# A change to a kernel

A Trainium2 kernel in raw Bass. Each change is traced through the code before it is run; then its result is given, and at the end why.

## The inputs

From the reference program:

~~~python
kernel_name = 'mk_cond_resid_d2_seqx_r8_5a005d'
~~~

The reference program's inputs, by name, type and shape:

~~~text
x: float32 [16, 128, 256]
cond_2048: float32 [16, 256]
L0_cond_W_ih: float32 [256, 768]
L0_cond_W_hh: float32 [256, 768]
L0_cond_b_ih: float32 [768]
L0_cond_b_hh: float32 [768]
L1_cond_ada_w: float32 [256, 1536]
L1_cond_ada_b: float32 [1536]
L1_cond_qkv_w: float32 [256, 6144]
L1_cond_qkv_b: float32 [6144]
L1_cond_out_w: float32 [2048, 256]
L1_cond_out_b: float32 [256]
L1_cond_ffn_w1: float32 [256, 1024]
L1_cond_ffn_b1: float32 [1024]
L1_cond_ffn_w2: float32 [1024, 256]
L1_cond_ffn_b2: float32 [256]
~~~

## The kernel

This version passes the check below. Parts that the changes do not touch are left out, as marked.

~~~python
import concourse.bass as bass
from concourse import mybir
from contextlib import ExitStack
import math
P = 128
B, T, D = 16, 128, 256
KD = D // P
GATES = 3 * D
GM = GATES // P
H, DH = 16, 128
INNER = H * DH
MLP = 4 * D
FM = MLP // P
ADA = 6 * D // P
QUAD = 4
NG = B // QUAD
N = QUAD * T
BS = 8
NBL = T // BS
GB = KD * B
assert BS * B == P
EPS = 1e-6
SCALE = DH ** -0.5
WCOLS = (3 * INNER * KD + H * D + KD * MLP + FM * D)
PB = 4
PC = WCOLS // (NBL * PB)
assert PC * PB * NBL == WCOLS
GK = 32 + 2 * GM
QKV_PIECES = -(-3 * INNER * KD // PC)
HEADS = NG * H
AHEAD = (0, 14)
NA = len(AHEAD)
ITEMS = NA * NBL
WHOLE = [d for d in range(HEADS) if d % H not in AHEAD]
SLOTS = [(which, head) for head in AHEAD for which in range(2)]
SLOTS += [(which, head) for which in range(3) for head in range(H) if (which, head) not in SLOTS]
AHEAD_PIECES = -(-2 * NA * KD * DH // PC)
LAG = 3
TILES = NG * FM
HALF = N // 2
ROWS_AT, BACK_AT = 13, 17
FORWARD, BACK, HIGH = {5: 0, 6: 1}, {10: 0, 11: 1}, {12: 0, 13: 1}
ROW_TILES = {1: (0, 0), 2: (0, 1), 4: (1, 0), 5: (1, 1)}
ADA_AT = 3
STATS, CENTRE, MODULATE = {6: 0, 7: 1}, {9: 0, 10: 1}, {11: 0, 12: 1}
VAR = 8
BI, BH, BA, BQ = 0, GM, 2 * GM, 2 * GM + ADA
BV = BQ + 2 * H
BO = BQ + 3 * H
B1 = BO + KD
B2 = B1 + FM
NB = B2 + KD
SH1, SC1, G1, SH2, SC2, G2 = (i * KD for i in range(6))
def build(nc, x, cols_in, gate_rows, W_ih, W_hh, ada_a, ada_r, ada_b, weights, out):
    f32, f16 = mybir.dt.float32, mybir.dt.float16
    ALU, ACT, AX = mybir.AluOpType, mybir.ActivationFunctionType, mybir.AxisListType
    ctx = ExitStack()
    with ctx:
        def sb(name, shape, dt=f32, scope=ctx):
            return scope.enter_context(nc.sbuf_tensor(name, shape, dt))
        def sem(name):
            return ctx.enter_context(nc.semaphore(name))
# ... lines 63 to 72 left out
        y_lo = sb("y_lo", [P, KD, B, T], f16)
        qk_hi = sb("qk_hi", [P, NA, 2, B, T], f16)
        qk_lo = sb("qk_lo", [P, NA, 2, B, T], f16)
        nhalf = sb("nhalf", [P, 8])
        spare = sb("spare", [P, 8])
# ... lines 78 to 113 left out
        st6 = sb("st6", [P, QUAD, 6])
        part = sb("part", [P, 3, QUAD])
        mean = sb("mean", [P, QUAD])
        msq = sb("msq", [P, QUAD])
# ... lines 118 to 144 left out
        bank = [ctx.enter_context(nc.psum_tensor(f"bank{i}", [P, 512], f32)) for i in range(8)]
        wih32, whh32 = (w32[:, i * KD * GATES:(i + 1) * KD * GATES].rearrange("p (k c) -> p k c", k=KD) for i in range(2))
        adar = w32[:, 0:KD * 4 * D].rearrange("p (k c) -> p k c", k=KD)
        bT = small[:, 0:NB]
        cond_row = small[:, NB:NB + GB]
        condT = cond_row.rearrange("p (k b) -> p k b", k=KD)
        condR = small[:, NB + GB:NB + GB + GB * BS].rearrange("p (k r) -> p k r", k=KD)
        AT_O = KD * 3 * INNER
# ... lines 153 to 158 left out
        def sems(names):
            return [sem(n) for n in names.split()]
# ... lines 161 to 170 left out
        (r_mm, hn_mm, z_mm, r_ok, z_ok, n_ok, npre_ok, u_ok, hhi_ok, h32_ok, hlo_ok) = sems(
            "r_mm hn_mm z_mm r_ok z_ok n_ok npre_ok u_ok hhi_ok h32_ok hlo_ok")
        xt_hi, xt_lo, xp_lo, qk_mm, qk_h, qk_l = sems("xt_hi xt_lo xp_lo qk_mm qk_h qk_l")
        xr_ok, lb_T, lb_st, lb_ag, lb_ve, lb_r, lb_a, lb_b, lb_B, lb_hi, lb_lo = sems(
            "xr_ok lb_T lb_st lb_ag lb_ve lb_r lb_a lb_b lb_B lb_hi lb_lo")
# ... lines 176 to 192 left out
        flat_prob = prob[:, :, :].rearrange("p j t -> p (j t)")
        def ahead_bank(e, n, part):
            ps = bank[4] if n < NBL - 1 else bank[6 + e]
            return ps[:, 2 * P + part * P:2 * P + (part + 1) * P].rearrange("p (b t) -> p b t", b=B)
        def whole_before(d):
            return sum(w < d for w in WHOLE)
        def up_bank(t):
            return bank[4 if t == 2 else t % 2]
        def by_block(ap):
            return ap.rearrange("p j (n t) -> p j n t", t=BS)
        @block.sync
        def _(sp):
            def load_x(n):
                sp.dma_start(x32[:, n % 4, :, :], x[n, :, :, :]).then_inc(x_in[n % 4], 16)
            def load_pieces(r):
                sp.dma_start(stage[:, r % 2, :], weights[:, r * PB * PC:(r + 1) * PB * PC]).then_inc(stage_in[r % 2], 16)
# ... lines 209 to 230 left out
            def turn(d):
                for half_ok, src, dst in ((p_h, p_hi, pT_hi), (p_l, p_lo, pT_lo)):
                    sp.wait_ge(half_ok, d + 1)
                    if d > 0:
                        sp.wait_ge(a_mm, d)
                    sp.dma_start_transpose(dst[:, :, :], src[:, :]).then_inc(p_turn, 16)
# ... lines 237 to 248 left out
        def _(pool):
# ... lines 250 to 260 left out
            pick_n = pick[:, 2 * GB:4 * GB].rearrange("p (m b s) -> p m b s", b=B, s=2)
            for i, at in enumerate((GM + 4, 4)):
                nc.gpsimd.tensor_copy(pick_n[:, :, :, i], sel[:, at:at + 2].unsqueeze(2).broadcast_to([GK, 2, B])
                                      ).then_inc(pick_ok, 1)
            pool.wait_ge(selrz_ok, 1)
            nc.gpsimd.tensor_copy(pick[:, 0:2 * GB].rearrange("p (m b) -> p m b", b=B),
                                  selrz[:, :].unsqueeze(2).broadcast_to([GK, 4, B])).then_inc(pick_ok, 1)
            def piece_low(j, t1):
                pool.wait_ge(piece_hi, j + 1)
                pool.wait_ge(hlo_ok, t1 + 1)
                r, i = j // PB, j % PB
                gtt(w_lo[:, j * PC:(j + 1) * PC], stage[:, r % 2, i * PC:(i + 1) * PC], w_hi[:, j * PC:(j + 1) * PC], sub
                    ).then_inc(piece_lo, 1)
            def rows_rstd(n):
                pool.wait_ge(lb_ve, n + 1)
                gtt(rsb[:, :], veb[:, :], nhalf[:, 0:1], ALU.pow).then_inc(lb_r, 1)
            def x_low(n):
                pool.wait_ge(xt_hi, n + 1)
                gtt(xb_lo[:, n % 2, :, :], x32[:, n % 4, :, :], xb_hi[:, n % 2, :, :], sub).then_inc(xp_lo, 1)
# ... lines 280 to 296 left out
            def norm_rstd(g):
                pool.wait_ge(ln_ve, g + 1)
                gtt(rstd[:, :], veps[:, :], nhalf[:, 0:QUAD], ALU.pow).then_inc(ln_rstd, 1)
            def norm_low(g):
                pool.wait_ge(ln_hi, 2 * g + 2)
                quad = slice(g * QUAD, (g + 1) * QUAD)
                gtt(y_lo[:, :, quad, :].rearrange("p k j t -> p j k t"), yf[:, :, :, :],
                    y_hi[:, :, quad, :].rearrange("p k j t -> p j k t"), sub).then_inc(ln_lo, 1)
            def sum_rest(g):
                quad = slice(g * QUAD, (g + 1) * QUAD)
                pool.wait_ge(o_res, KD * (g + 1))
                for k in range(KD):
                    gtt(xr_v[:, k, quad, :, :], xr_v[:, k, quad, :, :],
                        by_block(gb2[:, k, quad].unsqueeze(2).broadcast_to([P, QUAD, T])), add).then_inc(rest_a, 1)
                pool.wait_ge(rest_a, g * KD + KD)
                for k in range(KD):
                    op = gtt(xr_v[:, k, quad, :, :], xr_v[:, k, quad, :, :], by_block(xr2[:, k, quad, :]), add)
                op.then_inc(rest_ok, 1)
# ... lines 315 to 322 left out
        def _(pe):
            def product(ps, w, a, start, stop):
                mm = nc.tensor.matmul
                mm(ps, w[0], a[0], start=start, stop=False, skip_group_check=True)
                mm(ps, w[1], a[0], start=False, stop=False, skip_group_check=True)
                return mm(ps, w[0], a[1], start=False, stop=stop, skip_group_check=True)
            def x_bias(n):
                for ps, at, width in ((r_bank, 0, GB), (z_bank, GB, GB), (n_bank, 2 * GB, 2 * GB)):
                    nc.tensor.matmul(ps[n % 2][:, 0:BS * width], gpair[:, :],
                                     pick[:, at:at + width].unsqueeze(1).broadcast_to([GK, BS, width]), start=True,
                                     stop=False, skip_group_check=True)
            def gate_cols(n, m):
                c = slice(m % 2 * B, (m % 2 + 1) * B)
                return (r_cols[n % 2][:, :, c], z_cols[n % 2][:, :, c], n_cols[n % 2][:, :, c, 1])[m // 2]
            def x_products(n, order):
                for m, k, i in order:
                    w, a = ((wih_hi, xb_hi), (wih_lo, xb_hi), (wih_hi, xb_lo))[i]
                    nc.tensor.matmul(gate_cols(n, m), w[:, k, m * P:(m + 1) * P], a[:, n % 2, k, :], start=False,
                                     stop=False, skip_group_check=True)
            def rows_T(n):
                pe.wait_ge(xr_ok, 2 * (n + 1))
                for k in range(KD):
                    mm = nc.tensor.transpose(row_ps[:, k * P:(k + 1) * P], xr[:, k, n, :], ident[:, :])
                mm.then_inc(lb_T, 1)
            def rows_back(n):
                pe.wait_ge(lb_b, n + 1)
                for k in range(KD):
                    mm = nc.tensor.transpose(back_ps[:, k, :], rb[:, k * P:(k + 1) * P], ident[:, :])
                mm.then_inc(lb_B, 1)
            def row_modulation(half, k):
                mm = nc.tensor.matmul(bank[5 - half][:, 0:D], condR[:, k, :],
                                      adaw[:, k, half * D:(half + 1) * D], start=(k == 0), stop=(k == KD - 1))
                if k == KD - 1:
                    mm.then_inc(rows_mm, 1)
            def modulation(m):
                for k in range(KD):
                    mm = nc.tensor.matmul(bank[4][:, m * B:(m + 1) * B], adar[:, k, (m - G1) * P:(m - G1 + 1) * P],
                                          condT[:, k, :], start=(k == 0), stop=(k == KD - 1))
                if m == ADA - 1:
                    mm.then_inc(ada_mm, 1)
# ... lines 363 to 373 left out
            def tall_parts(order, which, t):
                n = SLOTS.index((which, WHOLE[0]))
                ps = bank[which][:, :].rearrange("p (j t) -> p j t", j=QUAD)[:, :, t]
                for k, i in order:
                    w, y = ((wq_hi, y_hi), (wq_lo, y_hi), (wq_hi, y_lo))[i]
                    mm = nc.tensor.matmul(ps, w[:, n, k, :], y[:, k, 0:QUAD, t], start=t.start == 0 and (k, i) == (0, 0),
                                          stop=(k, i) == (KD - 1, 2), skip_group_check=True)
                return mm
            def ahead(e, n, part):
                if part == 0:
                    pe.wait_ge(lb_lo, n + 1)
                    if n < NBL - 1 and NA * n + e > 0:
                        pe.wait_ge(qk_l, NA * n + e)
                w = SLOTS.index((part, AHEAD[e]))
                t = slice(n * BS, (n + 1) * BS)
                for k in range(KD):
                    mm = product(ahead_bank(e, n, part), (wq_hi[:, w, k, :], wq_lo[:, w, k, :]),
                                 (y_hi[:, k, :, t], y_lo[:, k, :, t]), k == 0, k == KD - 1)
                if part == 1:
                    mm.then_inc(qk_mm, 1)
            tall_rest = [(k, i) for k in range(KD) for i in range(3)]
            tall_at = {1: (0, 3), 2: (3, 4), 3: (4, 5), 4: (5, 8), 5: (8, 9), 6: (9, 12)}
            def gru_step(r, s):
                t1 = r * BS + (s + 1)
                rows = [(m, k, half) for m in range(2) for k in range(KD) for half in (whh_hi, whh_lo)]
                def high(m0, part=slice(None)):
                    for m, k, half in rows[part]:
                        w = slice((m0 + m) * P, (m0 + m + 1) * P)
                        nc.tensor.matmul(out(m0 + m), half[:, k, w], h_hi[:, k * B:(k + 1) * B, 1], start=False,
                                         stop=False, skip_group_check=True)
                def low(m0):
                    for m in range(2):
                        for k in range(KD):
                            mm = nc.tensor.matmul(out(m0 + m), whh_hi[:, k, (m0 + m) * P:(m0 + m + 1) * P],
                                                  h_lo[:, k * B:(k + 1) * B], start=False, stop=k == KD - 1,
                                                  skip_group_check=True)
                    return mm
                def out(m):
                    c = slice(m % 2 * B, (m % 2 + 1) * B)
                    return (r_cols[r % 2][:, s, c], z_cols[r % 2][:, s, c], n_cols[r % 2][:, s, c, 0])[m // 2]
# ... lines 414 to 425 left out
            for r in range(NBL):
                for s in range(BS):
# ... lines 428 to 443 left out
                    if s == 0 and r > 1:
                        ahead(0, r - 2, 1)
                    elif s in (2, 3) and r > 1 and NA > 1:
                        ahead(1, r - 2, s - 2)
                    elif s == 7 and r > 0:
# ... lines 449 to 464 left out
                    elif G1 <= r - ADA_AT < ADA and s == 6:
                        if r - ADA_AT == G1:
                            pe.wait_ge(rest_in, 16)
                        pe.wait_ge(qk_l, NA * (r - 1))
                        modulation(r - ADA_AT)
            rows_T(NBL - 1)
# ... lines 471 to 474 left out
            rows_back(NBL - 1)
            for part in range(2 * NA - 2):
                ahead(1, NBL - 2, part)
            for part in range(2):
                ahead(0, NBL - 1, part)
            def norm_rows(g):
                pe.wait_ge(o_res, KD * (g + 1))
                pe.wait_ge(ln_y, 2 * g)
                for j in range(QUAD):
                    for k in range(KD):
                        at = (j % 2 * KD + k) * P
                        mm = nc.tensor.transpose(bank[6 + j // 2][:, at:at + P], xr2[:, k, g * QUAD + j, :], ident[:, :])
                    if j % 2:
                        mm.then_inc(ln_T, 1)
            def norm_back(g):
                pe.wait_ge(ln_xn, 2 * g + 2)
                for j in range(QUAD):
                    for k in range(KD):
                        at = (j % 2 * KD + k) * P
                        mm = nc.tensor.transpose(bank[6 + j // 2][:, at:at + P], xn[:, j, k * P:(k + 1) * P], ident[:, :])
                    if j % 2:
                        mm.then_inc(ln_B, 1)
            def pair_rows(g, pair):
                pe.wait_ge(o_res, KD * (g + 1))
                if pair:
                    pe.wait_ge(ln_nat, 2 * g + 1)
                elif g > 0:
                    pe.wait_ge(ln_y, 2 * g)
                for i in range(2 * KD):
                    mm = nc.tensor.transpose(bank[4][:, i * P:(i + 1) * P], xr2[:, i % KD, g * QUAD + 2 * pair + i // KD, :],
                                             ident[:, :])
                mm.then_inc(ln_T, 1)
            def pair_back(g, pair):
                pe.wait_ge(ln_xn, 2 * g + pair + 1)
                if pair:
                    pe.wait_ge(ln_y, 2 * g + 1)
                else:
                    pe.wait_ge(ln_nat, 2 * g + 2)
                for i in range(2 * KD):
                    k = i % KD
                    mm = nc.tensor.transpose(bank[4][:, i * P:(i + 1) * P], xn[:, 2 * pair + i // KD, k * P:(k + 1) * P],
                                             ident[:, :])
                mm.then_inc(ln_B, 1)
            def project_out(d):
                g, head = d // H, d % H
                pe.wait_ge(a_l, d + 1)
                if d == 0:
                    pe.wait_ge(qk_l, ITEMS)
                elif head == 0:
                    pe.wait_ge(o_gated, g)
# ... lines 525 to 530 left out
            def tall(d, which, free, ready):
                g, head = d // H, d % H
                pe.wait_ge(free, whole_before(d))
                w = SLOTS.index((which, head))
                for k in range(KD):
                    mm = product(bank[which][:, :], (wq_hi[:, w, k, :], wq_lo[:, w, k, :]),
                                 (y_hi[:, k, g * QUAD:(g + 1) * QUAD, :], y_lo[:, k, g * QUAD:(g + 1) * QUAD, :]),
                                 k == 0, k == KD - 1)
                mm.then_inc(ready, 1)
            def queries(d):
                tall(d, 0, q_l, q_mm)
            def keys(d):
                tall(d, 1, k_l, k_mm)
            def values(d):
                g, head = d // H, d % H
                if d > 0:
                    pe.wait_ge(v_l, d)
                w = SLOTS.index((2, head))
                for j in range(QUAD):
                    for k in range(KD):
                        mm = product(bank[2][:, j * DH:(j + 1) * DH],
                                     (y_hi[:, k, g * QUAD + j, :], y_lo[:, k, g * QUAD + j, :]),
                                     (wq_hi[:, w, k, :], wq_lo[:, w, k, :]), j == 0 and k == 0, k == KD - 1)
                mm.then_inc(v_mm, 1)
            def scores(d):
                g, head = d // H, d % H
                if head not in AHEAD:
                    pe.wait_ge(q_l, whole_before(d) + 1)
                    pe.wait_ge(k_l, whole_before(d) + 1)
                elif d == 0:
                    pe.wait_ge(qk_l, NA * (NBL - 1) + 1)
                if d > 0:
                    pe.wait_ge(s_exp, d)
                for j in range(QUAD):
                    c = slice(j * T, (j + 1) * T)
                    if head in AHEAD:
                        e, b = AHEAD.index(head), g * QUAD + j
                        q, k = (tuple(half[:, e, part, b, :] for half in (qk_hi, qk_lo)) for part in range(2))
                    else:
                        q, k = (qT_hi[:, c], qT_lo[:, c]), (kT_hi[:, c], kT_lo[:, c])
                    mm = product(bank[3][:, c], q, k, j == 0, True)
                mm.then_inc(s_mm, 1)
            def attend(d):
                pe.wait_ge(p_turn, 32 * (d + 1))
                if d > 0:
                    pe.wait_ge(a_l, d)
                for j in range(QUAD):
                    c = slice(j * T, (j + 1) * T)
                    mm = product(bank[5][:, c], (v_hi[:, d % 3, c], v_lo[:, d % 3, c]),
                                 (pT_hi[:, j, :], pT_lo[:, j, :]), j == 0, True)
                mm.then_inc(a_mm, 1)
            def up(t):
                g, m = t // FM, t % FM
                quad = slice(g * QUAD, (g + 1) * QUAD)
                if m == 0:
                    pe.wait_ge(ln_lo, g + 1)
                if t == 2:
                    pe.wait_ge(ln_y, 2 * (NG - 1))
                elif t > 2:
                    pe.wait_ge(f_gelu, t - 1)
                w = slice(m * P, (m + 1) * P)
                for k in range(KD):
                    mm = product(up_bank(t)[:, :], (w1_hi[:, k, w], w1_lo[:, k, w]),
                                 (y_hi[:, k, quad, :], y_lo[:, k, quad, :]), k == 0, k == KD - 1)
                mm.then_inc(f_up, 1)
            def down(t):
                g, m = t // FM, t % FM
                pe.wait_ge(f_lo, t + 1)
                if m == 0 and g > 1:
                    pe.wait_ge(f_out, (g - 1) * QUAD)
                for k in range(KD):
                    w = slice(k * P, (k + 1) * P)
                    if g < NG - 1:
                        mm = product(bank[2 + g % 2 * 2 + k][:, :], (w2_hi[:, m, w], w2_lo[:, m, w]),
                                     (hid_hi[:, m % 2, :], hid_lo[:, m % 2, :]), m == 0, m == FM - 1)
                    else:
                        for half in range(2):
                            mm = down_half(m, k, half)
                mm.then_inc(f_down, 1)
            def down_half(m, k, half):
                w, c = slice(k * P, (k + 1) * P), slice(half * HALF, (half + 1) * HALF)
                return product(bank[4 + 2 * half + k][:, 0:HALF], (w2_hi[:, m, w], w2_lo[:, m, w]),
                               (hid_hi[:, m % 2, c], hid_lo[:, m % 2, c]), m == 0, m == FM - 1)
            def last_down():
                for half in range(2):
                    pe.wait_ge(f_lo, TILES + half)
                    for k in range(KD):
                        mm = down_half(FM - 1, k, half)
                    mm.then_inc(f_down, 1)
            for d in range(HEADS):
                g, i = d // H, d % H
                if d == 1:
                    pe.wait_ge(piece_lo, NBL * PB)
                late = g > 0 and i == LAG
                if d > WHOLE[0] and i not in AHEAD:
                    keys(d)
                if d >= LAG and not late:
                    project_out(d - LAG)
                values(d)
                if d > 1:
                    attend(d - 2)
                if g > 0 and i in FORWARD:
                    pair_rows(g - 1, FORWARD[i])
                if g > 0 and i in BACK:
                    pair_back(g - 1, BACK[i])
                if d == 0:
                    scores(0)
                    tall_parts(tall_rest, 0, last).then_inc(q_mm, 1)
                    tall_parts(tall_rest, 1, last).then_inc(k_mm, 1)
                    for part in range(2 * NA - 2):
                        ahead(1, NBL - 1, part)
                elif d == HEADS - 1:
                    pe.wait_ge(q_l, len(WHOLE))
                    up(0)
                elif (d + 1) % H not in AHEAD:
                    queries(d + 1)
                if late:
                    project_out(d - LAG)
                if d > 0:
                    scores(d)
            project_out(HEADS - 3)
            up(1)
            attend(HEADS - 2)
            up(2)
            pe.wait_ge(v_l, HEADS)
            pe.wait_ge(s_exp, HEADS)
            down(0)
            project_out(HEADS - 2)
            up(3)
            attend(HEADS - 1)
            down(1)
            project_out(HEADS - 1)
            down(2)
            for t in range(4, TILES):
                up(t)
                down(t - 1)
                if t == ROWS_AT:
                    pe.wait_ge(o_gated, NG)
                    norm_rows(NG - 1)
                elif t == BACK_AT:
                    norm_back(NG - 1)
            last_down()
        @block.scalar
        def _(act):
            copy, ident_f = ACT.Copy, ACT.Identity
            for full, w, landed in ((wih32, W_ih, wih_in), (whh32, W_hh, whh_in)):
                for k in range(KD):
                    act.dma_start(full[:, k, :], w[:, k, :]).then_inc(landed[k], 16)
            def x_high(n):
                act.wait_ge(x_in[n % 4], (n // 4 + 1) * 16)
                nc.scalar.activation(xb_hi[:, n % 2, :, :], x32[:, n % 4, :, :], copy).then_inc(xt_hi, 1)
            def y_high(n):
                act.wait_ge(lb_B, n + 1)
                nc.scalar.activation(y_hi[:, :, :, n * BS:(n + 1) * BS],
                                     back_ps.rearrange("p k (b t) -> p k b t", b=B), copy).then_inc(lb_hi, 1)
            def piece_high(j):
                r, i = j // PB, j % PB
                if i == 0:
                    act.wait_ge(stage_in[r % 2], (r // 2 + 1) * 16)
                nc.scalar.activation(w_hi[:, j * PC:(j + 1) * PC], stage[:, r % 2, i * PC:(i + 1) * PC], copy
                                     ).then_inc(piece_hi, 1)
            def ahead_high(e, n):
                act.wait_ge(qk_mm, NA * n + e + 1)
                t = slice(n * BS, (n + 1) * BS)
                for part in range(2):
                    at = BQ + part * H + AHEAD[e]
                    op = nc.scalar.activation(qk_hi[:, e, part, :, t], ahead_bank(e, n, part), ident_f, bias=bT[:, at:at + 1])
                op.then_inc(qk_h, 1)
            act.wait_ge(zero_ok, 1)
            nc.scalar.activation(zg[:, :], zr[:, :, 0], ACT.Sigmoid).then_inc(table_ok, 1)
            def gate_high(hi, full, landed, done, k):
                act.wait_ge(landed[k], 16)
                for c in halves:
                    nc.scalar.activation(hi[:, k, c], full[:, k, c], copy).then_inc(done, 1)
            x_high(0)
            gate_high(wih_hi, wih32, wih_in, wih_h, 0)
            gate_high(wih_hi, wih32, wih_in, wih_h, 1)
            for k in range(KD):
                gate_high(whh_hi, whh32, whh_in, whh_h, k)
            for r in range(NBL):
                for s in range(BS):
                    t1 = r * BS + (s + 1)
                    act.wait_ge(r_mm, t1)
                    nc.scalar.activation(zr[:, :, 1], r_cols[r % 2][:, s, :], ACT.Sigmoid).then_inc(r_ok, 1)
                    act.wait_ge(z_mm, t1)
                    nc.scalar.activation(zg[:, :], z_cols[r % 2][:, s, :], ACT.Sigmoid).then_inc(z_ok, 1)
                    nc.scalar.activation(zz[:, :, 1], z_cols[r % 2][:, s, :], ACT.Sigmoid, scale=-1.0)
                    act.wait_ge(npre_ok, t1)
                    nc.scalar.activation(nu[:, :, 0], npre[:, :, 1], ACT.Tanh).then_inc(n_ok, 1)
                    if r == 0 and s == 0:
                        x_high(1)
                    if s == 1 and r < NBL - 2:
                        x_high(r + 2)
                    elif s in (2, 4, 6, 7):
                        piece_high(r * PB + (2, 4, 6, 7).index(s))
                    elif s == 5 and r > 0:
                        y_high(r - 1)
                    elif s == 0 and r > 1:
                        ahead_high(0, r - 2)
                    elif s == 3 and r > 1 and NA > 1:
                        ahead_high(1, r - 2)
            nc.scalar.activation(spare[:, :], nhalf[:, :], ACT.Exp)
            ahead_high(0, NBL - 2)
            y_high(NBL - 1)
            if NA > 1:
                ahead_high(1, NBL - 2)
            ahead_high(0, NBL - 1)
            def norm_high(g, half):
                act.wait_ge(ln_y, 2 * g + half + 1)
                two = slice(2 * half, 2 * half + 2)
                b = slice(g * QUAD + 2 * half, g * QUAD + 2 * half + 2)
                nc.scalar.activation(y_hi[:, :, b, :].rearrange("p k j t -> p j k t"), yf[:, two, :, :], copy
                                     ).then_inc(ln_hi, 1)
            def gate_out(g, k, seqs=range(QUAD)):
                act.wait_ge(o_mm, g + 1)
                for j in seqs:
                    b = g * QUAD + j
                    op = nc.scalar.activation(gated[:, k, j, :], bank[6 + k][:, j * T:(j + 1) * T], ident_f,
                                              bias=gbo[:, k, b:b + 1], scale=ada[:, G1 + k, b:b + 1])
                if k == KD - 1 and seqs[-1] == QUAD - 1:
                    op.then_inc(o_gated, 1)
            def norm_copy(g, pair):
                act.wait_ge(ln_T, 2 * g + pair + 1)
                nc.scalar.activation(nat0[:, 2 * pair:2 * pair + 2, :], bank[4][:, :].rearrange("p (j d) -> p j d", j=2),
                                     copy).then_inc(ln_nat, 1)
            def prob_high(d):
                act.wait_ge(s_pn, d + 1)
                if d > 0:
                    act.wait_ge(p_turn, 32 * d)
                nc.scalar.activation(p_hi[:, :], flat_prob, copy).then_inc(p_h, 1)
            def softmax(d):
                act.wait_ge(s_nm, d + 1)
                if d > 0:
                    act.wait_ge(p_l, d)
                for j in range(QUAD):
                    op = nc.scalar.activation(prob[:, j, :], bank[3][:, j * T:(j + 1) * T], ACT.Exp,
                                              bias=nmx[:, j:j + 1], scale=SCALE, accum_out=den[:, j:j + 1])
                op.then_inc(s_exp, 1)
            def query_high(d):
                act.wait_ge(q_mm, whole_before(d) + 1)
                act.wait_ge(s_mm, d)
                nc.scalar.activation(qT_hi[:, :], bank[0][:, :], ident_f,
                                     bias=bT[:, BQ + d % H:BQ + d % H + 1]).then_inc(q_h, 1)
            def key_high(d):
                act.wait_ge(k_mm, whole_before(d) + 1)
                nc.scalar.activation(kT_hi[:, :], bank[1][:, :], ident_f,
                                     bias=bT[:, BQ + H + d % H:BQ + H + d % H + 1]).then_inc(k_h, 1)
            def value_high(d):
                act.wait_ge(v_mm, d + 1)
                nc.scalar.activation(v_hi[:, d % 3, :], bank[2][:, :], copy).then_inc(v_h, 1)
            def attend_high(d):
                act.wait_ge(a_mm, d + 1)
                nc.scalar.activation(aT_hi[:, d % 2, :], bank[5][:, :], ident_f,
                                     bias=bT[:, BV + d % H:BV + d % H + 1]).then_inc(a_h, 1)
            def feed_forward(t, parts=(slice(0, N),)):
                a = t % 2
                act.wait_ge(f_up, t + 1)
                if t > 1:
                    act.wait_ge(f_lo, t - 1)
                    act.wait_ge(f_down, t - 1)
                for i, c in enumerate(parts):
                    nc.scalar.activation(hf[:, a, c], up_bank(t)[:, c], ACT.Gelu,
                                         bias=bT[:, B1 + t % FM:B1 + t % FM + 1]).then_inc(f_gelu, 1)
                    act.wait_ge(f_gelu, t + i + 1)
                    nc.scalar.activation(hid_hi[:, a, c], hf[:, a, c], copy).then_inc(f_hi, 1)
            for d in range(HEADS):
                g, i = d // H, d % H
                if i not in AHEAD:
                    query_high(d)
                if d > 0:
                    softmax(d - 1)
                if i not in AHEAD:
                    key_high(d)
                if g > 0 and i == LAG:
                    gate_out(g - 1, 1)
                if d > 0:
                    prob_high(d - 1)
                value_high(d)
                if d == 1 and NA > 1:
                    ahead_high(1, NBL - 1)
                if d > 1:
                    attend_high(d - 2)
                if g > 0 and i == LAG - 1:
                    gate_out(g - 1, 0)
                if g > 0 and i in FORWARD:
                    norm_copy(g - 1, FORWARD[i])
                if g > 0 and i in HIGH:
                    norm_high(g - 1, HIGH[i])
            softmax(HEADS - 1)
            feed_forward(0)
            prob_high(HEADS - 1)
            attend_high(HEADS - 2)
            feed_forward(1)
            feed_forward(2)
            attend_high(HEADS - 1)
            for t in range(3, TILES - 1):
                feed_forward(t)
                if 4 <= t < 8:
                    gate_out(NG - 1, (t - 4) // 2, range(2 * (t % 2), 2 * (t % 2) + 2))
                elif t in (BACK_AT + 3, BACK_AT + 4):
                    norm_high(NG - 1, t - BACK_AT - 3)
            feed_forward(TILES - 1, (slice(0, HALF), slice(HALF, N)))
        @block.vector
        def _(dve):
            tt, ts, stt = nc.vector.tensor_tensor, nc.vector.tensor_scalar, nc.vector.scalar_tensor_tensor
            copy = nc.vector.tensor_copy
            nc.vector.memset(zz[:, :, :], 0.0)
            nc.vector.memset(zr[:, :, :], 0.0).then_inc(zero_ok, 1)
            nc.vector.memset(gpair[:, :], 0.0).then_inc(gpair0, 1)
            def spread(src, n):
                return src.unsqueeze(2).broadcast_to([P, n, B])
            dve.wait_ge(grow_in, 16)
            copy(ghi[:, :], grow[:, :]).then_inc(ghi_ok, 1)
            dve.wait_ge(gpair0, 1)
            copy(gpair[0:2 * GM, :], grow[0:2 * GM, :])
            dve.wait_ge(ghi_ok, 1)
            tt(gpair[32:GK, :], grow[32:GK, :], ghi[32:GK, :], ALU.subtract).then_inc(gpair_ok, 1)
            def gate_low(lo, full, hi, high, done, k):
                for i, c in enumerate(halves):
                    dve.wait_ge(high, 2 * k + i + 1)
                    tt(lo[:, k, c], full[:, k, c], hi[:, k, c], ALU.subtract).then_inc(done, 1)
            def x_low(n):
                dve.wait_ge(xt_hi, n + 1)
                tt(xb_lo[:, n % 2, :, :], x32[:, n % 4, :, :], xb_hi[:, n % 2, :, :], ALU.subtract).then_inc(xt_lo, 1)
            x_low(0)
            gate_low(wih_lo, wih32, wih_hi, wih_h, wih_l, 0)
            gate_low(wih_lo, wih32, wih_hi, wih_h, wih_l, 1)
            dve.wait_ge(small_in, 16)
            copy(hs[:, 1, BS - 1, :, 1], cond_row).then_inc(state_ok, 1)
            copy(h_hi[:, :, 1], cond_row).then_inc(hhi_ok, 1)
            dve.wait_ge(state_ok, 1)
            dve.wait_ge(hhi_ok, 1)
            tt(h_lo[:, :], cond_row, h_hi[:, :, 1], ALU.subtract).then_inc(hlo_ok, 1)
            for k in range(KD):
                gate_low(whh_lo, whh32, whh_hi, whh_h, whh_l, k)
            def rows_sum(n, t):
                dve.wait_ge(h32_ok, n * BS + t.stop)
                tt(xr[:, :, n, :].rearrange("p k (b t) -> p k b t", b=B)[:, :, :, t],
                   x32[:, n % 4, :, :].rearrange("p k (t b) -> p k b t", b=B)[:, :, :, t],
                   hs[:, n % 2, t, :, 1].rearrange("p t (k b) -> p k b t", b=B), ALU.add).then_inc(xr_ok, 1)
            def rows_stats(n):
                dve.wait_ge(lb_T, n + 1)
                nc.vector.bn_stats(stb[:, :], row_ps).then_inc(lb_st, 1)
            def rows_var(n):
                dve.wait_ge(lb_st, n + 1)
                nc.vector.bn_aggr(mvb[:, :], stb[:, :]).then_inc(lb_ag, 1)
                dve.wait_ge(lb_ag, n + 1)
                nc.vector.tensor_scalar_add(veb[:, :], mvb[:, 1:2], EPS).then_inc(lb_ve, 1)
            def rows_scale(n):
                dve.wait_ge(lb_ag, n + 1)
                dve.wait_ge(rows_ok, 2)
                stt(ra[:, :], row_ps, mvb[:, 0:1], scale_rows[:, :], ALU.subtract, ALU.mult).then_inc(lb_a, 1)
            def rows_shift(n):
                dve.wait_ge(lb_a, n + 1)
                dve.wait_ge(lb_r, n + 1)
                stt(rb[:, :], ra[:, :], rsb[:, :], shift_rows[:, :], ALU.mult, ALU.add).then_inc(lb_b, 1)
            def y_low(n):
                dve.wait_ge(lb_hi, n + 1)
                at = slice(n * BS, (n + 1) * BS)
                tt(y_lo[:, :, :, at], back_ps.rearrange("p k (b t) -> p k b t", b=B), y_hi[:, :, :, at],
                   ALU.subtract).then_inc(lb_lo, 1)
            def row_modulation(half):
                dve.wait_ge(rows_mm, half + 1)
                if half == 0:
                    tt(shift_rows[:, :], bank[5][:, 0:D], adab[:, 0:D], ALU.add).then_inc(rows_ok, 1)
                else:
                    stt(scale_rows[:, :], bank[4][:, 0:D], 1.0, adab[:, D:2 * D], ALU.add, ALU.add
                        ).then_inc(rows_ok, 1)
            def modulation_sums():
                dve.wait_ge(ada_mm, 1)
                tt(ada[:, G1:ADA, :], bank[4][:, G1 * B:ADA * B].rearrange("p (m b) -> p m b", b=B),
                   bT[:, BA + G1:BA + ADA].unsqueeze(2).broadcast_to([P, ADA - G1, B]), ALU.add).then_inc(ada_add, 1)
            def modulation_gates():
                dve.wait_ge(ada_add, 1)
                nc.vector.tensor_scalar_add(ada[:, SC2:SC2 + KD, :], ada[:, SC2:SC2 + KD, :], 1.0).then_inc(ada_ok, 1)
                for dst, gate_tile, bias in ((gbo, G1, BO), (gb2, G2, B2)):
                    tt(dst[:, :, :], ada[:, gate_tile:gate_tile + KD, :], spread(bT[:, bias:bias + KD], KD), ALU.mult
                       ).then_inc(ada_ok, 1)
            def ahead_low(e, n):
                dve.wait_ge(qk_h, NA * n + e + 1)
                t = slice(n * BS, (n + 1) * BS)
                for part in range(2):
                    at = BQ + part * H + AHEAD[e]
                    op = stt(qk_lo[:, e, part, :, t], ahead_bank(e, n, part), bT[:, at:at + 1], qk_hi[:, e, part, :, t],
                             ALU.add, ALU.subtract)
                op.then_inc(qk_l, 1)
            row_work = {0: rows_stats, 1: rows_var, 2: rows_scale, 3: rows_shift, 5: y_low}
            for r in range(NBL):
                for s in range(BS):
                    t1 = r * BS + (s + 1)
                    dve.wait_ge(r_ok, t1)
                    dve.wait_ge(hn_mm, t1)
                    nc.vector.tensor_tensor_scan(npre[:, :, :].rearrange("p j s -> p (j s)"),
                                                 zr[:, :, :].rearrange("p j s -> p (j s)"),
                                                 n_bank[r % 2][:, s * 2 * GB:(s + 1) * 2 * GB], 0.0,
                                                 ALU.mult, ALU.add).then_inc(npre_ok, 1)
                    dve.wait_ge(z_ok, t1)
                    before = hs[:, 1 - r % 2, BS - 1, :, 1] if s == 0 else hs[:, r % 2, s - 1, :, 1]
                    tt(nu[:, :, 1], zg[:, :], before, ALU.mult).then_inc(u_ok, 1)
                    dve.wait_ge(u_ok, t1)
                    dve.wait_ge(n_ok, t1)
                    gates = (zz[:, :, :].rearrange("p j s -> p (j s)"), nu[:, :, :].rearrange("p j s -> p (j s)"),
                             0.0, ALU.mult, ALU.add)
                    nc.vector.tensor_tensor_scan(h_hi[:, :, :].rearrange("p j s -> p (j s)"), *gates
                                                 ).then_inc(hhi_ok, 1)
                    nc.vector.tensor_tensor_scan(hs[:, r % 2, s, :, :].rearrange("p j s -> p (j s)"), *gates
                                                 ).then_inc(h32_ok, 1)
                    dve.wait_ge(h32_ok, t1)
                    tt(h_lo[:, :], hs[:, r % 2, s, :, 1], h_hi[:, :, 1], ALU.subtract).then_inc(hlo_ok, 1)
                    if r > 0 and s in row_work:
                        row_work[s](r - 1)
                    if r == 0 and s == 0:
                        x_low(1)
                    if s == 1 and r > 1:
                        ahead_low(0, r - 2)
                    elif s == 4 and r > 1 and NA > 1:
                        ahead_low(1, r - 2)
                    elif s == 6:
                        rows_sum(r, slice(0, 6))
                    elif s == 7:
                        rows_sum(r, slice(6, BS))
                    if r == 0 and s in (3, 5):
                        row_modulation(s // 5)
                    elif r == NBL - 1 and s == 5:
                        modulation_sums()
                    elif r == NBL - 1 and s == 7:
                        modulation_gates()
            for s, work in row_work.items():
                if s == 5:
                    ahead_low(0, NBL - 2)
                work(NBL - 1)
            if NA > 1:
                ahead_low(1, NBL - 2)
            ahead_low(0, NBL - 1)
            def rows(g, j):
                return nat0[:, j, :] if g < NG - 1 else bank[6 + j // 2][:, j % 2 * D:(j % 2 + 1) * D]
            def norm_stats(g, pair):
                if g < NG - 1:
                    dve.wait_ge(ln_nat, 2 * g + pair + 1)
                else:
                    dve.wait_ge(ln_T, 2 * g + pair + 1)
                for j in (2 * pair, 2 * pair + 1):
                    nc.vector.bn_stats(st6[:, j, :], rows(g, j)).then_inc(ln_st, 1)
            def norm_var(g):
                dve.wait_ge(ln_st, g * QUAD + QUAD)
                even_mean, even_m2, odd_mean, odd_m2 = (st6[:, :, i] for i in (1, 2, 4, 5))
                tt(part[:, 0, :], even_mean, odd_mean, ALU.add).then_inc(ln_ag, 1)
                tt(part[:, 1, :], even_mean, odd_mean, ALU.subtract).then_inc(ln_ag, 1)
                tt(part[:, 2, :], even_m2, odd_m2, ALU.add).then_inc(ln_ag, 1)
                dve.wait_ge(ln_ag, g * 6 + 3)
                ts(mean[:, :], part[:, 0, :], 0.5, None, ALU.mult).then_inc(ln_ag, 1)
                stt(msq[:, :], part[:, 1, :], 0.25, part[:, 1, :], ALU.mult, ALU.mult).then_inc(ln_ag, 1)
                ts(mvar[:, :], part[:, 2, :], 1.0 / D, EPS, ALU.mult, ALU.add).then_inc(ln_ag, 1)
                dve.wait_ge(ln_ag, g * 6 + 6)
                tt(veps[:, :], msq[:, :], mvar[:, :], ALU.add).then_inc(ln_ve, 1)
            def norm_scale(g, pair):
                dve.wait_ge(ln_rstd, g + 1)
                for j in (2 * pair, 2 * pair + 1):
                    op = ts(xn[:, j, :], rows(g, j), mean[:, j:j + 1], rstd[:, j:j + 1],
                            ALU.subtract, ALU.mult)
                op.then_inc(ln_xn, 1)
            def norm_modulate(g, pair):
                dve.wait_ge(ln_B, 2 * g + pair + 1)
                if g > 0:
                    dve.wait_ge(ln_lo, g)
                turned = bank[4] if g < NG - 1 else bank[6 + pair]
                for i in range(2 * KD):
                    j, k = 2 * pair + i // KD, i % KD
                    b = g * QUAD + j
                    op = ts(yf[:, j, k, :], turned[:, i * P:(i + 1) * P], ada[:, SC2 + k, b:b + 1],
                            ada[:, SH2 + k, b:b + 1], ALU.mult, ALU.add)
                op.then_inc(ln_y, 1)
            def score_max(d):
                dve.wait_ge(s_mm, d + 1)
                nc.vector.reduce_max(mx[:, :], bank[3][:, :].rearrange("p (j s) -> p j s", j=QUAD),
                                     AX.X).then_inc(s_mx, 1)
                dve.wait_ge(s_mx, d + 1)
                nc.vector.tensor_scalar_mul(nmx[:, :], mx[:, :], -SCALE).then_inc(s_nm, 1)
            def value_low(d):
                dve.wait_ge(v_h, d + 1)
                tt(v_lo[:, d % 3, :], bank[2][:, :], v_hi[:, d % 3, :], ALU.subtract).then_inc(v_l, 1)
            def prob_low(d):
                dve.wait_ge(p_h, d + 1)
                tt(p_lo[:, :], flat_prob, p_hi[:, :], ALU.subtract).then_inc(p_l, 1)
            def softmax(d):
                dve.wait_ge(s_exp, d + 1)
                nc.vector.reciprocal(rden[:, :], den[:, :]).then_inc(s_rd, 1)
                dve.wait_ge(s_rd, d + 1)
                tt(prob[:, :, :], prob[:, :, :], rden[:, :].unsqueeze(2).broadcast_to([P, QUAD, T]),
                   ALU.mult).then_inc(s_pn, 1)
            def query_low(d):
                dve.wait_ge(q_h, whole_before(d) + 1)
                stt(qT_lo[:, :], bank[0][:, :], bT[:, BQ + d % H:BQ + d % H + 1], qT_hi[:, :], ALU.add,
                    ALU.subtract).then_inc(q_l, 1)
            def key_low(d):
                dve.wait_ge(k_h, whole_before(d) + 1)
                stt(kT_lo[:, :], bank[1][:, :], bT[:, BQ + H + d % H:BQ + H + d % H + 1], kT_hi[:, :], ALU.add,
                    ALU.subtract).then_inc(k_l, 1)
            def attend_low(d):
                dve.wait_ge(a_h, d + 1)
                stt(aT_lo[:, d % 2, :], bank[5][:, :], bT[:, BV + d % H:BV + d % H + 1], aT_hi[:, d % 2, :], ALU.add,
                    ALU.subtract).then_inc(a_l, 1)
            def residual(g, k):
                quad = slice(g * QUAD, (g + 1) * QUAD)
                dve.wait_ge(o_gated, g + 1)
                tt(by_block(xr2[:, k, quad, :]), by_block(gated[:, k, :, :]), xr_v[:, k, quad, :, :], ALU.add
                   ).then_inc(o_res, 1)
            def feed_forward(t, parts=(slice(0, N),)):
                for i, c in enumerate(parts):
                    dve.wait_ge(f_hi, t + i + 1)
                    tt(hid_lo[:, t % 2, c], hf[:, t % 2, c], hid_hi[:, t % 2, c], ALU.subtract).then_inc(f_lo, 1)
            def sum_group(g, seqs):
                dve.wait_ge(f_down, (g + 1) * FM + (seqs[0] // 2 if g == NG - 1 else 0))
                dve.wait_ge(rest_ok, g + 1)
                for j in seqs:
                    b = g * QUAD + j
                    for k in range(KD):
                        if g < NG - 1:
                            total = bank[2 + g % 2 * 2 + k][:, j * T:(j + 1) * T]
                        else:
                            total = bank[4 + j // 2 * 2 + k][:, j % 2 * T:(j % 2 + 1) * T]
                        op = stt(xr2[:, k, b, :].rearrange("p (n t) -> p n t", t=BS),
                                 total.rearrange("p (n t) -> p n t", t=BS),
                                 ada[:, G2 + k, b:b + 1], xr_v[:, k, b, :, :], ALU.mult, ALU.add)
                    op.then_inc(f_out, 1)
            for d in range(HEADS):
                g, i = d // H, d % H
                if d > 0:
                    score_max(d - 1)
                if i not in AHEAD:
                    query_low(d)
                if g > 0:
                    if i == LAG + 1:
                        residual(g - 1, 1)
                    if i in STATS:
                        norm_stats(g - 1, STATS[i])
                    if i == VAR:
                        norm_var(g - 1)
                    if i in CENTRE:
                        norm_scale(g - 1, CENTRE[i])
                    if i in MODULATE:
                        norm_modulate(g - 1, MODULATE[i])
                if d > 0:
                    softmax(d - 1)
                if i not in AHEAD:
                    key_low(d)
                if d > 0:
                    prob_low(d - 1)
                value_low(d)
                if d == 1 and NA > 1:
                    ahead_low(1, NBL - 1)
                if d > 1:
                    attend_low(d - 2)
                if g > 0 and i == LAG:
                    residual(g - 1, 0)
            score_max(HEADS - 1)
            softmax(HEADS - 1)
            feed_forward(0)
            prob_low(HEADS - 1)
            attend_low(HEADS - 2)
            feed_forward(1)
            feed_forward(2)
            attend_low(HEADS - 1)
            for t in range(3, TILES - 1):
                feed_forward(t)
                if t >= FM and t % FM < 2:
                    sum_group(t // FM - 1, range(2 * (t % FM), 2 * (t % FM) + 2))
                elif t == FM + 2:
                    for k in range(KD):
                        residual(NG - 1, k)
# ... lines 1101 to 1113 left out
def kernel(**inputs):
# ... lines 1115 to 1122 left out
    def by_partition(w):
        return w.reshape(-1, P, w.shape[-1]).transpose(1, 0, 2)
# ... lines 1125 to 1146 left out
    for name, value in host.items():
        v = _np.ascontiguousarray(value)
        arrays[f"in_{name}"] = v
        args.append(nc.dram_tensor(f"in_{name}", v.shape, mybir.dt.from_np(v.dtype), kind="ExternalInput").ap())
    args.append(nc.dram_tensor("out", (P, KD, B, T), mybir.dt.float32, kind="ExternalOutput").ap())
# ... lines 1152 to 1156 left out
~~~

## The check

Each version is built for the chip and then run in the instruction-level simulator with its race detector on. The run must end, and the outputs must be finite and agree with the reference within bounds. A version can fail by a data race, a semaphore race, a deadlock, NaN or inf, wrong values, a read of memory that it has not written, or a refusal by the build. The simulator fills memory that was never written with NaN and refuses most reads of bytes that still belong to an earlier tile.

## Change 1, to the kernel above

~~~diff
--- before.py
+++ after.py
@@ -906,14 +906,15 @@
                 for dst, gate_tile, bias in ((gbo, G1, BO), (gb2, G2, B2)):
                     tt(dst[:, :, :], ada[:, gate_tile:gate_tile + KD, :], spread(bT[:, bias:bias + KD], KD), ALU.mult
                        ).then_inc(ada_ok, 1)
-            def ahead_low(e, n):
-                dve.wait_ge(qk_h, NA * n + e + 1)
+            def ahead_low(e, n, parts=range(2)):
                 t = slice(n * BS, (n + 1) * BS)
-                for part in range(2):
+                for part in parts:
                     at = BQ + part * H + AHEAD[e]
+                    dve.wait_ge(qk_h, NA * n + e + 1)
                     op = stt(qk_lo[:, e, part, :, t], ahead_bank(e, n, part), bT[:, at:at + 1], qk_hi[:, e, part, :, t],
                              ALU.add, ALU.subtract)
-                op.then_inc(qk_l, 1)
+                    if part == 1:
+                        op.then_inc(qk_l, 1)
             row_work = {0: rows_stats, 1: rows_var, 2: rows_scale, 3: rows_shift, 5: y_low}
             for r in range(NBL):
                 for s in range(BS):
@@ -941,8 +942,8 @@
                         row_work[s](r - 1)
                     if r == 0 and s == 0:
                         x_low(1)
-                    if s == 1 and r > 1:
-                        ahead_low(0, r - 2)
+                    if s < 2 and r > 1:
+                        ahead_low(0, r - 2, [s])
                     elif s == 4 and r > 1 and NA > 1:
                         ahead_low(1, r - 2)
                     elif s == 6:
~~~

### Trace

1. Contents of the diff.
 - Hunk 1, signature: `ahead_low(e, n, parts=range(2))` replaces `ahead_low(e, n)`.
 - Hunk 1, wait: `dve.wait_ge(qk_h, NA * n + e + 1)` moves into the part loop.
 - Hunk 1, increment: `op.then_inc(qk_l, 1)` now depends on `part == 1`. The lines touch `qk_lo`, `qk_hi`, `ahead_bank` (bank 4, or bank 6+e for the last block), `qk_h` and `qk_l`.
 - Hunk 2: the call for head index 0 moves from s == 1 alone to s == 0 with `[0]` and s == 1 with `[1]`, for block r-2.

2. Values of `qk_l`. With NA = 2 and NBL = 16 there are 32 items. At r = 2, s = 0, part 0 gives no increment; at s = 1, part 1 gives `qk_l` = 1. At s = 4, `ahead_low(1, 0)` runs both default parts and gives 2. At r = 8, block 6: 13 after s = 1, 14 after s = 4. At r = 15, block 13: 27, then 28. The tail calls with default parts give 29 to 31, and the call at d == 1 gives 32. Each item still adds exactly one, in the old order, so `pe.wait_ge(qk_l, ITEMS)` and `pe.wait_ge(qk_l, NA * (r - 1))` meet the same counts.

3. Does the new `if` swallow another arm of the chain? The other arms are s == 4, 6 and 7, and s < 2 hits none of them. `row_work` runs before the chain, and `x_low(1)` needs r == 0. For r < 2 the test is false, as before. All arms keep their work.

4. Is the bank complete when part 0 is read at s = 0? PE issues `ahead(0, r-2, 1)` at s = 0, whose last matmul raises `qk_mm`. ScalarE at s = 0 runs `ahead_high(0, r-2)`: it waits for `qk_mm` >= 2(r-2)+1, copies both parts, and raises `qk_h` on the second. VectorE waits for `qk_h` >= 2(r-2)+1. For r = 2 that is 1, so the read follows both matmuls and both ScalarE reads. ScalarE is a strict FIFO, so the first half of `qk_hi` is also done when the second raises `qk_h`. The value 1 cannot come from another item, because item (1, 0) raises it only at s = 3. No early read.

5. Can the earlier wait form a cycle? VectorE at r, s = 0 now stops after `hhi_ok`, `h32_ok`, `hlo_ok` for t1 and after `rows_stats(r-1)`, until ScalarE finishes `ahead_high(0, r-2)`. ScalarE reaches that after the tanh of t1, which needs `npre_ok` t1, already given. It then needs `qk_mm` from PE. `gru_step` is partly left out, as are the PE lines just before the `ahead` call, so PE's exact position is not visible.
 The printed lines still bound it. In the old order VectorE's next instruction was at s = 1, behind `dve.wait_ge(r_ok, t1+1)`. That `r_ok` is raised by ScalarE only after `ahead_high(0, r-2)` in its own program order. So even before the change nothing VectorE did past s = 0 could happen until PE's `ahead(0, r-2, 1)` had completed. The new wait stands at a point that already depended on the same event, with no VectorE increment between the new wait and the old block. PE therefore loses no increment it could have had. The same holds for Pool and SP. At r = 15 the structure is identical: `modulation_sums` and `modulation_gates` come at s = 5 and 7. No cycle.

6. Does PE write bank 4 while part 0 or part 1 is read? The Trainium skill's PSUM page says that two engines in one bank and quadrant raise an error even at disjoint columns, so the whole bank counts. After `ahead(0, r-2, 1)` the next printed PE use is `ahead(1, r-2, 0)` at s = 2. It waits for `qk_l` >= 2(r-2)+1, raised on part 1 at s = 1. Since part 0 was issued earlier on VectorE's strict FIFO, both reads are done. `modulation` at s = 6 waits for `qk_l` >= 2(r-1), above both. `row_modulation` into bank 4 is read by VectorE at r = 0, s = 5, long before r = 2. ScalarE next reads the bank in `ahead_high(1, r-2)` at s = 3, behind `qk_mm` for item 1, which follows PE's `qk_l` wait.
 The definitions of `row_ps` and `back_ps` are left out. Could `row_ps` share bank 4, with `rows_T` writing it? `modulation` leaves columns from G1*B = 128 up to 192 of bank 4 standing from r = 7 until `modulation_sums` at r = 15. A 256-column `row_ps` in the low half would overwrite them each block, and the upper half is the ahead area. So it is not there. `back_ps`, also 256 columns wide, is excluded by the same argument. The gap closes.

7. Does the gap between the two parts expose `qk_lo` or `qk_hi`? Part 0 writes `qk_lo[:, 0, 0, :, t]` and part 1 writes `[:, 0, 1, :, t]`, disjoint slices. Block r-2 of `qk_hi` is written once and never rewritten. Readers of `qk_lo` are in `scores`, behind `qk_l`, whose part 1 increment follows part 0. Earlier completion of part 0 only adds margin.

8. Same-engine neighbours at s = 0: `rows_stats(r-1)` writes `stb`, the moved stt writes `qk_lo`, and the next scan writes `npre`. None share bytes. The next step's `before` reads `hs`, which the stt does not touch. The operand forms are unchanged: one PSUM input, one SBUF tensor, one [P, 1] scalar, fp16 output in SBUF. The default-parts calls now wait for the same `qk_h` value twice; the second passes at once and nothing clears the semaphore.

9. Weighing. Counts, banks and values are unchanged, and the arithmetic is the same. The riskiest new access is the VectorE read of bank 4 for part 0 at s = 0. It is closed in front by `dve.wait_ge(qk_h, NA * n + e + 1)` and behind by PE's `pe.wait_ge(qk_l, NA * n + e)`. The remaining doubt lies in the left-out PE lines, which the `r_ok` argument bounds. The forecast is a pass.

Verdict before the run: it passes the check (chance of passing: 95 in 100).

### Result

The version passed the check. It also gave the right result on a Trainium2 chip.

## Why change 1 passed

A near version failed with a data race:

~~~text
PsumBankConflict: PSUM bank conflict (core 0): DVE READ(bank4) and the earlier Activation READ(bank4) both use PSUM bank 4, partitions 0-31, and nothing orders them: the earlier instruction is Activation instruction #96 and engine DVE is only synchronized with Activation instructions through #95.
Prior Instruction I-12386 : ACT Activation out=[dt.float16@qk_hi_set+2048:[[8192, 128], [128, 16], [1, 8]]] in=[dt.float32@bank4_set+384:[[512, 128], [1, 128]], dt.float32@small_set+40:[[372, 128], [1, 1]], 1, 0] func=ActivationFunctionType.Identity  update:S[qk_h]++1
[cut]
~~~

From that version to this one:

~~~diff
--- before.py
+++ after.py
@@ -695,6 +695,6 @@
                 for part in range(2):
                     at = BQ + part * H + AHEAD[e]
-                    nc.scalar.activation(qk_hi[:, e, part, :, t], ahead_bank(e, n, part), ident_f, bias=bT[:, at:at + 1]
-                                         ).then_inc(qk_h, 1)
+                    op = nc.scalar.activation(qk_hi[:, e, part, :, t], ahead_bank(e, n, part), ident_f, bias=bT[:, at:at + 1])
+                op.then_inc(qk_h, 1)
             act.wait_ge(zero_ok, 1)
             nc.scalar.activation(zg[:, :], zr[:, :, 0], ACT.Sigmoid).then_inc(table_ok, 1)
@@ -911,5 +911,5 @@
                 for part in parts:
                     at = BQ + part * H + AHEAD[e]
-                    dve.wait_ge(qk_h, 2 * (NA * n + e) + part + 1)
+                    dve.wait_ge(qk_h, NA * n + e + 1)
                     op = stt(qk_lo[:, e, part, :, t], ahead_bank(e, n, part), bT[:, at:at + 1], qk_hi[:, e, part, :, t],
                              ALU.add, ALU.subtract)
~~~

The risky place is `ahead_low(0, r - 2, [0])`: VectorE now reads bank 4 at s == 0, the same step in which ScalarE runs `ahead_high(0, r-2)` on that bank.

`dve.wait_ge(qk_h, NA * n + e + 1)` keeps it right. ScalarE raises `qk_h` once per item, through `op.then_inc(qk_h, 1)` after both parts, so even VectorE's part 0 waits for ScalarE's part 1 read.

The near version raised `qk_h` per part and waited for `2 * (NA * n + e) + part + 1`. VectorE's part 0 could then start after ScalarE's part 0 alone. The message fits: the earlier Activation reads `bank4_set+384`, which is 2 * 128 + 128, the part 1 columns, and writes `qk_hi_set+2048`, part 1 of head index 0, block 0. VectorE is synchronized through #95 and the conflict is #96. That the VectorE read is part 0 is likely, since its own line is cut.

The columns are disjoint, but the rule, in the message and the Trainium skill's PSUM page alike, goes by bank and 32-partition quadrant, reads against reads included.

Behind the reads, `ahead(1, r-2, 0)` waits for `qk_l` from part 1. The earlier wait adds no cycle, because the s == 1 `r_ok` already came after `ahead_high(0, r-2)`.

The trace in hindsight. The forecast was right. Step 4 decided it: `qk_h` rises only after both ScalarE reads. Step 6 supplied the whole-bank rule that makes this matter, and step 5 the `r_ok` argument against a cycle.

One statement is false. Step 6 says "columns from G1*B = 128 up to 192". G1 is 2 * KD = 4 and B is 16, so the modulation columns run from 64 up to 192. The overlap argument still holds with 64.

Steps 5 and 6 touched left-out lines: the PE code around `ahead`, and the definitions of `row_ps` and `back_ps`, whose placement step 6 inferred. The simulator pass supports those inferences for this build. The separate chip result was right too.

To carry over. When a two-part PSUM read is split so that its first part runs earlier, check that its wait covers the other engine's reads of the whole bank and quadrant, not only of the same columns.
